# A change to a kernel

A Trainium2 kernel in raw Bass. Each change is traced through the code before it is run; then its result is given, and at the end why.

## The inputs

From the reference program:

~~~python
kernel_name = 'mk_conv_preact_d4_conv_nchw128_r2_cf0417'
~~~

The reference program's inputs, by name, type and shape:

~~~text
x: float32 [4, 64, 128, 128]
L0_conv_gn_w: float32 [64]
L0_conv_gn_b: float32 [64]
L0_conv_w1: float32 [64, 64]
L0_conv_b1: float32 [64]
L0_conv_w2: float32 [64, 64]
L0_conv_b2: float32 [64]
L1_conv_w_d: float32 [64, 64, 9]
L1_conv_b_d: float32 [64]
L1_conv_w_u: float32 [64, 64, 9]
L1_conv_b_u: float32 [64]
L1_conv_w_r: float32 [64, 64, 9]
L1_conv_b_r: float32 [64]
L1_conv_w_l: float32 [64, 64, 9]
L1_conv_b_l: float32 [64]
L2_conv_kernel_td: float32 [64, 1, 9, 64]
L2_conv_kernel_dt: float32 [64, 1, 9, 64]
L2_conv_kernel_lr: float32 [64, 1, 9, 64]
L2_conv_kernel_rl: float32 [64, 1, 9, 64]
L3_conv_qkv_w: float32 [192, 64]
L3_conv_qkv_b: float32 [192]
L3_conv_o1_w: float32 [64, 64]
L3_conv_o1_b: float32 [64]
L3_conv_o2_w: float32 [64, 64]
L3_conv_o2_b: float32 [64]
L3_conv_kln_w: float32 [8, 1, 8]
L3_conv_kln_b: float32 [8, 1, 8]
L3_conv_vln_w: float32 [8, 1, 8]
L3_conv_vln_b: float32 [8, 1, 8]
~~~

## The kernel

This version passes the check below. Parts that the changes do not touch are left out, as marked.

~~~python
import math
import numpy as np
import concourse.bass as bass
from concourse import mybir
from contextlib import ExitStack
def build_program(nc, D, out):
    F32, F32R = mybir.dt.float32, mybir.dt.float32r
    ALU, ACT, AX = mybir.AluOpType, mybir.ActivationFunctionType, mybir.AxisListType
    B, C, H, W = 4, 64, 128, 128
    P = 2 * C
    HALF = W // 2
    ROW = B * HALF
    PAIRS = H // 2
    TAPS2 = 5
    PADDED = HALF + 4
    EDGE = 2
    TAP_ORDER = (2, 1, 3, 0, 4)
    CR = 8
    CHUNKS = H // CR
    NT = CR * HALF
    WH = HALF // 2
    RING_ROWS = 64
    LATE_W = WH // 2
    STRIPE_ROWS = 16
    STREAMS = 2 * H // STRIPE_ROWS
    TURN_PARTS = 4
    QUADS, LAST_QUADS = 32, 2
    UNITS = QUADS
    ADDS = B * (QUADS - LAST_QUADS) + 2 * LAST_QUADS
    LATE_ADDS = 2 * LAST_QUADS
    WARM_STATS, WARM_BLOCK, WARM_SWEEP, WARM_TURN = 4, 5, 4, 16
    SUMMED = (2, 3)
    EPS = 1e-5
    HEADS, HD = 8, 8
    HU = HD - 1
    KVN = 2 * HEADS * HU
    PARTS = NT // P
    KV_COLS = PARTS * KVN
    GROUPS = 2 * PARTS * 2 * HEADS
    KV_TILES = B * CHUNKS
    KV_BANKS, KV_SLOTS = 3, 4
    GRAM_LAG, SCALE_LAG = 4, 2
    N_PIX = H * W
    sweeps = []
    for layer in (0, 1):
        sweeps += [(layer, "H", False), (layer, "H", True), (layer, "W", False), (layer, "W", True)]
    NS = len(sweeps)
    ctx = ExitStack()
    with ctx:
        def sb(name, shape, dt=F32):
            return ctx.enter_context(nc.sbuf_tensor(name, shape, dt))
        def sem(name):
            return ctx.enter_context(nc.semaphore(name))
        state = sb("state", [P, H, 2, B, WH])
        state_b = state[:].rearrange("p (hp s) g b w -> p hp s g b w", s=2)
# ... lines 56 to 58 left out
        stripe_a = sb("stripe_a", [P, STRIPE_ROWS * B * WH])
        stripe_b = sb("stripe_b", [P, STRIPE_ROWS * B * WH])
        stripes = [s_[:].rearrange("p (r b w) -> p r b w", b=B, w=WH) for s_ in (stripe_a, stripe_b)]
        x_row = [[sb(f"x_row{c}{k}", [P, 2, PADDED]) for k in range(2)] for c in range(2)]
        biased_row = sb("biased_row", [P, 2, B, HALF])
        turn_ring = sb("turn_ring", [P, 2, 2, 2, 2, WH])
        w_taps = sb("w_taps", [P, 2, 2, TAPS2, P])
        sweep_bias = sb("sweep_bias", [P, NS])
        sweep_nbias = sb("sweep_nbias", [P, NS])
        gmats = sb("gmats", [P, 2, P])
        vecs = sb("vecs", [P, 6])
        stats = sb("stats", [P, B, CHUNKS, 6])
        quad_bn = stats[:].rearrange("p b j s -> p (b j) s").rearrange("p (b z) s -> p b z s", b=2)
# ... lines 72 to 89 left out
        def in_ring(n):
            ring[0] += n
            assert ring[0] <= RING_ROWS * B * WH
            return ring[1][:, ring[0] - n:ring[0]]
# ... lines 94 to 121 left out
        bq = sb("bq", [C, 1])
        q_col = sb("q_col", [C, B])
        v_o1 = sb("v_o1", [P, 2, C])
        BANK = 512
        pair = [ctx.enter_context(nc.psum_tensor(f"banks{2 * i}_{2 * i + 1}", [P, 2 * BANK], F32)) for i in range(4)]
        bank = [pair[i // 2][:, (i % 2) * BANK:(i % 2 + 1) * BANK] for i in range(8)]
        resid, resid_rows = D["resid"], D["resid_rows"]
        x_loaded = [sem(f"x_loaded{j}") for j in range(CHUNKS)]
        consts_loaded = sem("consts_loaded")
        memory_set = sem("memory_set")
        small_operand_ready = sem("small_operand_ready")
        small_product_done = sem("small_product_done")
        variance_ready = sem("variance_ready")
# ... lines 135 to 142 left out
        ffn_added = sem("ffn_added")
        row_ready = [sem(f"row_ready{c}") for c in range(2)]
        row_stored = [sem(f"row_stored{c}") for c in range(2)]
        conv_done = [sem(f"conv_done{c}") for c in range(2)]
        biased_row_ready = sem("biased_row_ready")
        taps_loaded = [sem(f"taps_loaded{k}") for k in range(2)]
        pair_turned = [sem(f"pair_turned{k}") for k in range(2)]
        resid_stored = sem("resid_stored")
        resid_turned = sem("resid_turned")
        chunk_stored = [sem(f"chunk_stored{j}") for j in range(CHUNKS)]
        late_loaded = sem("late_loaded")
        stripe_loaded = [sem(f"stripe_loaded{k}") for k in range(2)]
        resid_added = sem("resid_added")
        last_added = sem("last_added")
# ... lines 157 to 164 left out
        shift_ready = sem("shift_ready")
        ffn_squares_summed = sem("ffn_squares_summed")
        squares_summed = sem("squares_summed")
        halves_crossed = [sem(f"halves_crossed{j}") for j in range(CHUNKS)]
# ... lines 169 to 173 left out
        kv_done = sem("kv_done")
# ... lines 175 to 188 left out
        block = ctx.enter_context(nc.Block())
        STEPS = H - 1
        def quad_at(z):
            if z < 16:
                return 1, slice(z * 8, z * 8 + 8), slice(0, WH)
            if z < 24:
                return 0, slice((z - 16) * 16, (z - 15) * 16), slice(16, 32)
            if z < 28:
                return 0, slice((z - 24) * 32, (z - 23) * 32), slice(8, 16)
            lo = 4 if z < 30 else 0
            return 0, slice(z % 2 * 64, z % 2 * 64 + 64), slice(lo, lo + 4)
        def quad_cells(z, b):
            g, rows_, ws = quad_at(z)
            return state[:, rows_, g, b, ws]
        def quad_residual(z, b):
            g, rows_, ws = quad_at(z)
            if z >= 24:
                return late_res[:, rows_, b, ws]
            at = rows_.start % STRIPE_ROWS
            return stripes[quad_stream(z) % 2][:, at:at + rows_.stop - rows_.start, b, ws]
        def quad_stream(z):
            return z // 2 if z < 16 else z - 8
        def steps_before(z):
            return STEPS if z >= 30 else (64, 96, 112, 120)[(z >= 16) + (z >= 24) + (z >= 28)] - 1
        def added_through(layer, z, b):
            return ADDS * layer + (B * z + b + 1 if z < QUADS - LAST_QUADS else B * (QUADS - LAST_QUADS) + 2 * (z - QUADS + LAST_QUADS) + b - 1)
        def due_after(z):
            return 2 * z + (3 if z < 16 else 4)
        def hbase(n):
            return sum(STEPS + (0 if rev else 1) for _, _, rev in sweeps[:n])
        def row_count(n):
            return STEPS * n
        def row_of(rev, i, k):
            return (H - 1 - k) - 2 * i if rev else 2 * i + k
        def tile_of(j, b):
            return half_rows[:, bass.ts(j, 2 * CR), b, :]
        def by_halves(ap):
            return ap.rearrange("p b (g w) -> p g b w", g=2)
        def cells(n, images, i, k, g):
            _, along, rev = sweeps[n]
            if along == "H":
                return state[:, row_of(rev, i, k), :, images, :]
            s = (1 - k) if rev else k
            w = (HALF - 1 - g * WH) - i if rev else i - g * WH if g else i
            return state_b[:, :, s, g, images, w].rearrange("p h b -> p b h")
        def half_of(q, b):
            at = (q + b) % 2
            return slice(at * C, (at + 1) * C)
        def halves(n, i):
            return 1 - i // WH if sweeps[n][2] else i // WH
        def as_cells(n, ap):
            return by_halves(ap) if sweeps[n][1] == "H" else ap
        def slot(n, k):
            return (k + 1) % 2 if sweeps[n][2] else k
        @block.sync
        def _(sp):
            for j in range(CHUNKS):
                sp.dma_start(state[:, j * CR:(j + 1) * CR, :, :, :].rearrange("p r g b w -> p r (g b w)"),
                             D["x"][:, j * CR:(j + 1) * CR, :]).then_inc(x_loaded[j], 16)
            def load_taps(n):
                if n >= 2:
                    sp.wait_ge(conv_done[1], STEPS * (n - 1))
                sp.dma_start(w_taps[:, n % 2, :, :, :], D["taps"][n]).then_inc(taps_loaded[n % 2], 16)
            sp.wait_ge(memory_set, 17)
            load_taps(0)
            with sp.Fori(0, CHUNKS) as j:
                sp.wait_ge(ffn_added, j * B + B)
                sp.dma_start(resid_rows[:, bass.ts(j, CR * 2 * B * WH)],
                             state[:].rearrange("p (j r) g b w -> p j (r g b w)", r=CR)[:, j, :]).then_inc(resid_stored, 16)
            load_taps(1)
            def turn_residual(hp):
                def block(images, q, r, to_q, to_s):
                    old = resid_rows.rearrange("(q c) (hp r g b w) -> q r hp c g b w", q=2, r=2, g=2, b=B, w=WH)
                    new = resid.rearrange("hp (q c) s (g b w) -> q s hp c g b w", q=2, g=2, b=B)
                    for g in range(2):
                        sp.dma_start(new[to_q, to_s, hp, :, g, images, :].rearrange("hp c b w -> hp c (b w)"),
                                     old[q, r, hp, :, g, images, :].rearrange("hp c b w -> hp c (b w)")).then_inc(resid_turned, 16)
                for q in range(2):
                    for r in range(2):
                        block(slice(0, 2), q, r, r, q)
                        block(slice(2, 4), q, r, q, q ^ r)
            sp.wait_ge(resid_stored, 16 * CHUNKS)
            for part in range(TURN_PARTS):
                turn_residual(slice(part * PAIRS // TURN_PARTS, (part + 1) * PAIRS // TURN_PARTS))
            for layer in (0, 1):
                n = 4 * layer + 1
                sp.wait_ge(row_stored[0], STEPS * n + 1)
                sp.wait_ge(turn_seeded, layer + 1)
                def turn(m, k):
                    hp = m * -2 + (PAIRS - 1 - k)
                    for s in range(2):
                        for q in range(2):
                            sp.dma_start(state_b[q * C:(q + 1) * C, hp, s, :, 0:2, :],
                                         turn_ring[s * C:(s + 1) * C, k, q, :, :, :]).then_inc(pair_turned[k], 16)
                turn(0, 0)
                sp.wait_ge(row_stored[0], STEPS * n + 3)
                turn(0, 1)
                load_taps(n + 1)
                with sp.Fori(1, PAIRS // 2) as m:
                    for k in range(2):
                        sp.wait_ge(row_stored[0], m * 4 + (STEPS * n + 2 * k + 1))
                        turn(m, k)
                load_taps(n + 2)
# ... lines 292 to 298 left out
                def load_stripe(q):
                    if q >= 2:
                        sp.wait_ge(resid_added, added_through(layer, 2 * (q - 2) + 1 if q < 10 else q + 6, B - 1))
                    at, g = q % (H // STRIPE_ROWS) * STRIPE_ROWS, 0 if q >= H // STRIPE_ROWS else 1
                    for s in range(2):
                        sp.dma_start(stripes[q % 2].rearrange("p (hp s) b w -> p hp s (b w)", s=2)[:, :, s, :],
                                     resid.rearrange("hp p s n -> p hp s n")
                                     [:, at // 2:(at + STRIPE_ROWS) // 2, s, g * B * WH:(g + 1) * B * WH]).then_inc(stripe_loaded[q % 2], 16)
                def store_half(hp, g, done):
                    for s in range(2):
                        sp.dma_start(resid.rearrange("hp p s n -> p hp s n")[:, hp, s, g * B * WH:(g + 1) * B * WH],
                                     state_b[:, hp, s, g, :, :].rearrange("p hp b w -> p hp (b w)")).then_inc(done, 16)
                def store_upper(q):
                    sp.wait_ge(resid_added, added_through(layer, 2 * q + 1, B - 1))
                    hp = slice(q * STRIPE_ROWS // 2, (q + 1) * STRIPE_ROWS // 2)
                    store_half(hp, 1, upper_stored)
                def cross(hp, g, done):
                    def block(images, q, s, from_q, from_s):
                        sp.dma_start(state_b[q * C:(q + 1) * C, hp, s, g, images, :].rearrange("c hp b w -> c hp (b w)"),
                                     resid.rearrange("hp (r c) s (g b w) -> r c hp s g b w", r=2, g=2, b=B)
                                     [from_q, :, hp, from_s, g, images, :].rearrange("c hp b w -> c hp (b w)")).then_inc(done, 16)
                    for k in range(2):
                        block(slice(0, 2), k, 1 - k, 1 - k, k)
                        block(slice(2, 4), 1, k, 1, 1 - k)
# ... lines 323 to 339 left out
                if layer == 0:
# ... lines 341 to 344 left out
                    for q in range(H // STRIPE_ROWS):
                        cross(slice(q * STRIPE_ROWS // 2, (q + 1) * STRIPE_ROWS // 2), 1, upper_crossed)
                    sp.wait_ge(resid_added, ADDS)
                    sp.wait_ge(last_added, LATE_ADDS)
                    first, rest = slice(0, 1), slice(1, CR // 2)
                    store_half(first, 0, first_stored)
# ... lines 351 to 356 left out
                    for j in range(1, CHUNKS + 1):
                        if j < CHUNKS:
                            store_half(slice(j * CR // 2, (j + 1) * CR // 2), 0, chunk_stored[j])
                        sp.wait_ge(chunk_stored[j - 1], 32)
                        cross(rest if j == 1 else slice((j - 1) * CR // 2, j * CR // 2), 0, halves_crossed[j - 1])
                    load_taps(5)
            with sp.Fori(0, CHUNKS) as j:
                sp.wait_ge(ffn_added, j * B + (B * CHUNKS + B))
                sp.dma_start(out[:, bass.ts(j, CR * ROW)], state[:].rearrange("p (j r) g b w -> p j (r g b w)", r=CR)[:, j, :]
                             ).then_inc(out_stored, 16)
            sp.wait_ge(out_stored, 16 * CHUNKS)
        @block.gpsimd
        def _(pool):
# ... lines 370 to 380 left out
            nc.gpsimd.memset(ones[:].bitcast(F32), 1.0).then_inc(memory_set, 1)
            pool.wait_ge(memory_set, 13)
            for row in (0, C // 2, C, C + C // 2):
                nc.gpsimd.memset(picks[row:row + 1, :].bitcast(F32), 1.0).then_inc(memory_set, 1)
            pool_steps = [0]
            def pool_done(ins):
                pool_steps[0] += 1
                ins.then_inc(pool_link, 1)
                pool.wait_ge(pool_link, pool_steps[0])
# ... lines 390 to 401 left out
            def tails(n):
                slot_ = n % KV_SLOTS
                pool.wait_ge(deviation_ready, n + 1)
                if n >= KV_SLOTS:
                    pool.wait_ge(gram_done, n - KV_SLOTS + 1)
                tail = gram_kv[:, slot_, :, :, :, HU]
                nc.gpsimd.tensor_scalar(tail, sdev[:, slot_, :].rearrange("p (u v h) -> p u v h", v=2, h=HEADS),
                                        EPS, None, ALU.add).then_inc(tails_ready, 1)
                pool.wait_ge(tails_ready, n + 1)
                nc.gpsimd.tensor_tensor(dprod[:, slot_, :].rearrange("p (u h) -> p u h", h=HEADS),
                                        tail[:, :, 0, :], tail[:, :, 1, :], ALU.mult).then_inc(scale_product_ready, 1)
            def scale_x(layer):
                base = B * CHUNKS * layer
                pool.wait_ge(coefs_ready, 5 if layer else 1)
                for j in range(CHUNKS):
                    for b in range(layer, B):
                        pool.wait_ge(ffn_up_done, base + j * B + b + 1)
                        xs = half_rows[:, j * 2 * CR:(j + 1) * 2 * CR, b, :]
                        nc.gpsimd.tensor_scalar(xs, xs, a1[:, b:b + 1], cb[:, b:b + 1], ALU.mult,
                                                ALU.add).then_inc(x_scaled_by_pool, 1)
            scale_x(0)
            def scale_first_row(layer):
                pool.wait_ge(coefs_ready, 2 + layer)
                for c in range(2):
                    pool.wait_ge(row_ready[c], hbase(4 * layer) + 1)
                for b in range(B):
                    xs = state[:, 0, :, b, :]
                    nc.gpsimd.tensor_scalar(xs, xs, gn_a[:, b:b + 1], gn_c[:, b:b + 1], ALU.mult, ALU.add).then_inc(first_row_scaled, 1)
            def add_residual(layer):
                for z in range(QUADS):
                    for c in range(2):
                        pool.wait_ge(row_stored[c], STEPS * (4 * layer + 3) + steps_before(z))
                    if z < 24:
                        q = quad_stream(z)
                        pool.wait_ge(stripe_loaded[q % 2], 32 * (STREAMS // 2 * layer + q // 2 + 1))
                    else:
                        pool.wait_ge(late_loaded, 16 * 16 * (layer + 1))
                    for b in range(0 if z < QUADS - LAST_QUADS else 2, B):
                        nc.gpsimd.tensor_tensor(quad_cells(z, b), quad_cells(z, b), quad_residual(z, b), ALU.add).then_inc(resid_added, 1)
# ... lines 441 to 448 left out
                def store(i, k):
                    pool.wait_ge(row_ready[1], i * 2 + (hbase(n) + k))
                    row = x_row[1][slot(n, k)]
                    for blk, at in ((low, row_of(True, i, k)), (high, row_of(True, i, 1 - k))):
                        if k == 0 and blk == high:
                            pool.wait_ge(biased_row_ready, i * 2 + (row_count(n) + 1))
                        last = nc.gpsimd.tensor_copy(state[blk, at, :, 2:4, :],
                                                     by_halves(row[blk, :, 2:2 + HALF]))
                    last.then_inc(row_stored[1], 1)
# ... lines 458 to 474 left out
        def _(act):
# ... lines 476 to 491 left out
            def root(k):
                act.wait_ge(variance_ready, k)
                nc.scalar.activation(gn_t[:, 1, :], gn_var[:], ACT.Sqrt, bias=eps_t[:]).then_inc(root_ready, 1)
            root(1)
            root(2)
            def ffn(layer, func):
                base = B * CHUNKS * layer
                act.wait_ge(coefs_ready, 5 if layer else 1)
                def tile(j, b):
                    t = j * B + (b + base)
                    act.wait_ge(ffn_up_done, t + 1)
                    nc.scalar.activation(hid[:, b, :], bank[b], func, bias=ffn1_b[:, b:b + 1]).then_inc(hidden_ready, 1)
                def scale(j):
                    xs = tile_of(j, 0)
                    nc.scalar.activation(xs, xs, ACT.Identity, scale=a1[:, 0:1], bias=cb[:, 0:1]).then_inc(x_scaled, 1)
                def square(j, b):
                    act.wait_ge(ffn_added, j * B + b + 1)
                    act.wait_ge(shift_ready, 1)
                    if not isinstance(j, int) or j > 1:
                        act.wait_ge(ffn_squares_summed, j * 2 + (b - 5))
                    nc.scalar.activation(sq[:, b - 2, 0:NT].rearrange("p (r w) -> p r w", w=WH), tile_of(j, b), ACT.Square,
                                         bias=minus_shift[:, b:b + 1], accum_out=sums[:, 1, b, bass.ds(j, 1)]
                                         ).then_inc(ffn_squares_summed, 1)
                def chunk(j, squares):
                    tile(j, 0)
                    tile(j, 1)
                    if layer:
                        scale(j)
                    if squares:
                        square(j + -1, 2)
                    tile(j, 2)
                    if squares:
                        square(j + -1, 3)
                    tile(j, 3)
                chunk(0, False)
                if layer == 0:
                    chunk(1, False)
                    chunk(2, True)
                with act.Fori(1 if layer else 3, CHUNKS) as j:
                    chunk(j, layer == 0)
                if layer == 0:
                    for b in (2, 3):
                        square(CHUNKS - 1, b)
            ffn(0, ACT.Relu)
            def rows(n):
                layer, along, rev = sweeps[n]
                first, start = n % 4 == 0, row_count(n)
                if first:
                    root(3 + layer)
                    act.wait_ge(coefs_ready, 2 + layer)
                    if layer == 0:
                        act.wait_ge(resid_stored, 16 * CHUNKS)
                    else:
                        act.wait_ge(upper_crossed, 64 * H // STRIPE_ROWS)
                        act.wait_ge(first_crossed, 64)
                if n % 4 == 2:
                    for k in range(2):
                        act.wait_ge(pair_turned[k], 64 * (PAIRS // 2) * (layer + 1))
                    act.wait_ge(row_stored[1], STEPS * n)
                elif n % 4 != 0:
                    act.wait_ge(row_stored[0], STEPS * n)
                    act.wait_ge(row_stored[1], STEPS * n)
                def row(i, k, g):
                    if first:
# ... lines 556 to 563 left out
                if first:
                    for b in range(B):
                        if layer and b % 2 == 0:
                            act.wait_ge(row_stored[b // 2], STEPS * n)
                        last = nc.scalar.activation(x_row[b // 2][0][:, b % 2, 2:2 + HALF].rearrange("p (g w) -> p g w", g=2),
                                                    state[:, 0, :, b, :], ACT.Identity, scale=gn_a[:, b:b + 1], bias=gn_c[:, b:b + 1])
# ... lines 570 to 574 left out
                if n % 4 == 1:
                    nc.scalar.activation(turn_ring[:, 0, 1, :, :, :], state[:, H - 1, :, 0:2, :], ACT.Copy).then_inc(turn_seeded, 1)
                def next_row(i, k, g=0):
                    for c in range(2):
                        act.wait_ge(row_ready[c], i * 2 + (hbase(n) + k - 2 + (0 if rev else 1)))
                        if (c == 0 or n % 4 != 1) and (not isinstance(i, int) or STEPS * n + k):
                            act.wait_ge(row_stored[c], i * 2 + (STEPS * n + k - 2))
                    row(i, k, g)
                if n == 0:
                    next_row(1, 0)
                    next_row(1, 1)
                if n == 4:
                    for j in range(CHUNKS):
                        act.wait_ge(halves_crossed[j], 64)
                        with act.Fori(max(j * CR // 2, 1), (j + 1) * CR // 2) as i:
                            for k in range(2):
                                next_row(i, k)
                elif n % 4 == 3:
                    with act.Fori(1, WH) as i:
                        for k in range(2):
                            next_row(i, k, halves(n, 1))
                    for i in range(WH, PAIRS):
                        for k in range(2):
                            next_row(i, k, halves(n, WH))
                            for z in range(QUADS - LAST_QUADS):
                                if due_after(z) + 1 >= 2 * (i - WH) + k >= due_after(z):
                                    quad_moments(layer, z, 2 + 2 * (i - WH) + k - due_after(z))
                else:
                    for start, stop in ((2 if n == 0 else 1, WH), (WH, PAIRS)):
                        with act.Fori(start, stop) as i:
                            for k in range(2):
                                next_row(i, k, halves(n, start))
            def quad_sum(layer, z, b):
                at = 2 * QUADS * layer + 2 * z + b - 2
                act.wait_ge(resid_added, added_through(layer, z, b))
                if at >= 4:
                    act.wait_ge(quad_summed, at - 3)
                    act.wait_ge(squares_summed, at - 3 - (2 if z == 1 else 0))
                src = quad_cells(z, b)
                nc.scalar.activation(bank[2 + b][:, z % 2 * 256:z % 2 * 256 + 256].rearrange("p (r w) -> p r w", w=src.shape[-1]),
                                     src, ACT.Identity, accum_out=sums[:, 0, b, z:z + 1]).then_inc(quad_summed, 1)
            def quad_square(layer, z, b):
                at = 2 * QUADS * layer + 2 * z + b - 2
                if at >= 4:
                    act.wait_ge(squares_summed, at - 3)
                act.wait_ge(shift_ready, layer + 2)
                src = quad_cells(z, b)
                nc.scalar.activation(bank[4 + b][:, z % 2 * 256:z % 2 * 256 + 256].rearrange("p (r w) -> p r w", w=src.shape[-1]),
                                     src, ACT.Square, bias=minus_shift[:, b:b + 1],
                                     accum_out=sums[:, 1, b, z:z + 1]).then_inc(squares_summed, 1)
            def quad_moments(layer, z, b):
                quad_sum(layer, z, b)
                if z == 1 and b == 3:
                    for z0 in range(2):
                        quad_square(layer, z0, 2)
                        quad_square(layer, z0, 3)
                elif z > 1:
                    quad_square(layer, z, b)
            def last_quads(layer):
                for z in range(QUADS - LAST_QUADS, QUADS):
                    for b in (2, 3):
                        quad_moments(layer, z, b)
# ... lines 637 to 645 left out
            def kv_banks(n):
                return pair[n % KV_BANKS][:].rearrange("p (q n) -> p q n", q=2)[:, :, 0:KV_COLS]
            def kv_square(n):
                act.wait_ge(kv_done, n + 1)
                if n >= 2:
                    act.wait_ge(group_sums_ready, n - 1)
                nc.scalar.activation(sq[:, n % 2, :].rearrange("p (q n) -> p q n", q=2), kv_banks(n), ACT.Square).then_inc(kv_squared, 1)
            def kv_root(n):
                act.wait_ge(group_sums_ready, n + 1)
                if n >= KV_SLOTS:
                    act.wait_ge(tails_ready, n - KV_SLOTS + 1)
                nc.scalar.activation(sdev[:, n % KV_SLOTS, :], ssum[:, n % KV_SLOTS, :], ACT.Sqrt, scale=1.0 / HU).then_inc(deviation_ready, 1)
            def kv_copy(n):
                if n >= KV_SLOTS:
                    act.wait_ge(gram_done, n - KV_SLOTS + 1)
                nc.scalar.activation(gram_kv[:, n % KV_SLOTS, :, :, :, 0:HU].rearrange("p (q t) v h e -> p q (t v h) e", q=2),
                                     kv_banks(n).rearrange("p q (g e) -> p q g e", e=HU), ACT.Copy).then_inc(kv_copied, 1)
# ... lines 663 to 672 left out
        def _(pe):
            steps = [0]
            def stat_product(g, cols):
                steps[0] += 1
                pe.wait_ge(small_operand_ready, steps[0])
                nc.tensor.matmul(bank[7][:, 0:cols.shape[-1]], gmats[:, g, :], cols, start=True, stop=True).then_inc(small_product_done, 1)
            def keep_warm(products):
                for _ in range(products):
                    nc.tensor.matmul(bank[5][:, 0:P], gmats[:, 0, :], ones[:].bitcast(F32), start=True, stop=True)
            pe.wait_ge(consts_loaded, 16 * 9)
            stat_product(0, mv[:, :, 0])
            stat_product(0, gn_t[:, 3, :])
            stat_product(1, gn_t[:, 2, :])
            keep_warm(WARM_STATS)
            steps[0] += 1
            pe.wait_ge(small_operand_ready, steps[0])
            nc.tensor.matmul(bank[7][:, 0:B], ffn1_w[:], aff[:, 1, :], start=True, stop=True).then_inc(small_product_done, 1)
            keep_warm(WARM_BLOCK)
            def ffn(layer):
                base = B * CHUNKS * layer
                pe.wait_ge(coefs_ready, 5 if layer else 1)
                def up(j, b):
                    for q in range(2):
                        src, dst = slice(q * C, (q + 1) * C), half_of(q, b)
                        last = nc.tensor.matmul(bank[b][dst], ffn1_s[src, b, src],
                                                half_rows[src, j * 2 * CR:(j + 1) * 2 * CR, b, :], start=True, stop=True)
                    last.then_inc(ffn_up_done, 1)
                def down(j, b):
                    pe.wait_ge(hidden_ready, base + j * B + b + 1)
                    if j:
                        pe.wait_ge(ffn_added, base + (j - 1) * B + b + 1)
                    for q in range(2):
                        src, dst = half_of(q, b), slice(q * C, (q + 1) * C)
                        last = nc.tensor.matmul(bank[B + b][dst], ffn2_w[src, layer, src], hid[src, b, :], start=True, stop=True)
                    last.then_inc(ffn_down_done, 1)
                for j in range(CHUNKS):
                    for first in (0, 2):
                        up(j, first)
                        up(j, first + 1)
                        if first:
                            down(j, 0)
                            down(j, 1)
                        elif j:
                            down(j - 1, 2)
                            down(j - 1, 3)
                down(CHUNKS - 1, 2)
                down(CHUNKS - 1, 3)
            ffn(0)
            def conv(n, c, k, hcount):
                par, src = slot(n, k), slot(n, 1 - k)
                out_ps = bank[2 * c + par][:, 0:2 * HALF].rearrange("p (b w) -> p b w", b=2)
                halves_of = [slice(q * C, (q + 1) * C) for q in range(2)]
                weights = w_taps[:, n % 2, 1 if c and not par else 0]
                crossed = c and par
                def product(inner, r, s, start, stop):
                    lo, hi = (0, HALF) if start else (max(0, EDGE - s), min(HALF, HALF + EDGE - s))
                    return nc.tensor.matmul(out_ps[halves_of[1 - r if crossed else r], :, lo:hi], weights[inner, s, halves_of[r]],
                                            x_row[c][src][inner, :, s + lo:s + hi], start=start, stop=stop)
                def whole_taps(starting):
                    for at in range(TAPS2 - 1):
                        for r in range(2):
                            if c == 0 and r and at == TAPS2 - 2:
                                pe.wait_ge(row_ready[1], hcount)
                            last = product(slice(0, P), r, TAP_ORDER[at] if at < TAPS2 - 2 else (0, TAPS2 - 1)[r],
                                           starting and at == 0, not starting and at == TAPS2 - 2)
                    return last
                def single_taps(starting):
                    for r, s in enumerate((TAPS2 - 1, 0)):
                        last = product(halves_of[1 - r if c and not par else r], r, s, starting, not starting)
                    return last
                if c == 0:
                    pe.wait_ge(row_ready[0], hcount)
                    whole_taps(True)
                    last = single_taps(False)
                else:
                    single_taps(True)
                    last = whole_taps(False)
                last.then_inc(conv_done[c], 1)
            def sweep(n):
                rev = sweeps[n][2]
                before = hbase(n) + (0 if rev else 1)
                pe.wait_ge(taps_loaded[n % 2], 16 * (n // 2 + 1))
                for c in range(2):
                    conv(n, c, 1, before)
                with pe.Fori(1, PAIRS) as i:
                    for k in range(2):
                        for c in range(2):
                            conv(n, c, k, i * 2 + (before + k - 1))
# ... lines 761 to 770 left out
            def operands():
                steps[0] += 1
                pe.wait_ge(small_operand_ready, steps[0])
            pe.wait_ge(weights_folded, 1)
            pe.wait_ge(basis_ready, 1)
            for b in range(B):
                at = bank[4][:, b * KVN:(b + 1) * KVN].rearrange("p (g e) -> p g e", e=HU)
# ... lines 778 to 842 left out
            def link(ins):
                chain[0] += 1
                ins.then_inc(dve_link, 1)
                dve.wait_ge(dve_link, chain[0])
            gp, gq, rt = [0], [0], [0]
            def to_pe(ins):
                ins.then_inc(small_operand_ready, 1)
                gq[0] += 1
                dve.wait_ge(small_product_done, gq[0])
            def rsqrt(dst, var):
                nc.vector.tensor_copy(gn_var[:], var).then_inc(variance_ready, 1)
                rt[0] += 1
                dve.wait_ge(root_ready, rt[0])
                link(nc.vector.reciprocal(dst, gn_t[:, 1, :]))
            def from_bn_stats():
                for b in range(B):
                    ins = nc.vector.bn_aggr(mv[:, b, :], stats[:, b, :, :].rearrange("p j s -> p (j s)"))
                to_pe(ins)
            def group_norm():
                link(nc.vector.tensor_copy(gn_mean[:], bank[7][:, 0:B]))
                link(nc.vector.tensor_tensor(gn_t[:, 0, :], mv[:, :, 0], gn_mean[:], ALU.subtract))
                link(nc.vector.tensor_tensor(gn_t[:, 0, :], gn_t[:, 0, :], gn_t[:, 0, :], ALU.mult))
                to_pe(nc.vector.tensor_tensor(gn_t[:, 3, :], gn_t[:, 0, :], mv[:, :, 1], ALU.add))
                rsqrt(gn_a[:], bank[7][:, 0:B])
                link(nc.vector.scalar_tensor_tensor(gn_c[:], gn_mean[:], -1.0, gn_a[:], ALU.mult, ALU.mult))
# ... lines 868 to 899 left out
            def ffn(layer, with_stats):
                base = B * CHUNKS * layer
                def add(j, b, summed):
                    if layer and b == 0:
                        dve.wait_ge(x_scaled, j + 1)
                    else:
                        dve.wait_ge(x_scaled_by_pool, j * (B - layer) + (B * CHUNKS * layer + b + 1 - layer))
                    dve.wait_ge(ffn_down_done, j * B + (base + b + 1))
                    xs = tile_of(j, b)
                    ps = bank[B + b].rearrange("p (r w) -> p r w", w=WH)
                    if summed:
                        nc.vector.scalar_tensor_tensor(xs, ps, 1.0, xs, ALU.mult, ALU.add,
                                                       accum_out=sums[:, 0, b, bass.ds(j, 1)]).then_inc(ffn_added, 1)
                        return
                    nc.vector.tensor_tensor(xs, ps, xs, ALU.add).then_inc(ffn_added, 1)
                    if with_stats:
                        dve.wait_ge(ffn_added, j * B + (base + b + 1))
                        nc.vector.bn_stats(stats[:, b, j, :], xs).then_inc(dve_link, 1)
                if not with_stats:
                    with dve.Fori(0, CHUNKS) as j:
                        for b in range(B):
                            add(j, b, False)
                    return
                for b in range(B):
                    add(0, b, False)
                chain[0] += B
                dve.wait_ge(dve_link, chain[0])
                for b in SUMMED:
                    ins = nc.vector.bn_aggr(mv[:, b, :], stats[:, b, 0, :])
                link(ins)
                nc.vector.tensor_scalar(minus_shift[:, 2:4], mv[:, 2:4, 0], -1.0, None, ALU.mult).then_inc(shift_ready, 1)
                link(nc.vector.tensor_scalar(first_tile[:], mv[:, 2:4, :].rearrange("p b s -> p s b"), 1.0 / CHUNKS, None, ALU.mult))
                with dve.Fori(1, CHUNKS) as j:
                    for b in range(B):
                        add(j, b, b in SUMMED)
                chain[0] += (CHUNKS - 1) * (B - len(SUMMED))
                dve.wait_ge(dve_link, chain[0])
                for b in range(B):
                    if b not in SUMMED:
                        nc.vector.bn_aggr(mv[:, b, :], stats[:, b, :, :].rearrange("p j s -> p (j s)"))
                dve.wait_ge(ffn_added, B * CHUNKS)
                dve.wait_ge(ffn_squares_summed, len(SUMMED) * (CHUNKS - 1))
                means = gn_t[:, 2:4, 2:4]
                link(nc.vector.tensor_reduce(means, sums[:, :, 2:4, 1:CHUNKS], axis=AX.X, op=ALU.add))
                link(nc.vector.scalar_tensor_tensor(means, means, 1.0 / (CR * HALF * CHUNKS), first_tile[:], ALU.mult, ALU.add))
                nc.vector.tensor_copy(mv[:, 2:4, 0], gn_t[:, 2, 2:4])
                link(nc.vector.tensor_tensor(gn_t[:, 0, 2:4], gn_t[:, 2, 2:4], minus_shift[:, 2:4], ALU.add))
                link(nc.vector.tensor_tensor(gn_t[:, 0, 2:4], gn_t[:, 0, 2:4], gn_t[:, 0, 2:4], ALU.mult))
                to_pe(nc.vector.tensor_tensor(mv[:, 2:4, 1], gn_t[:, 3, 2:4], gn_t[:, 0, 2:4], ALU.subtract))
# ... lines 949 to 987 left out
                    def turned_pair(i, k, left):
                        if left is not None:
                            dve.wait_ge(pair_turned[k], left)
                        for r in range(2):
                            for c in range(2):
                                step(i, r, c, 0, k)
# ... lines 994 to 1020 left out
            def quad_stats(layer, z, b):
                if z < QUADS - LAST_QUADS:
                    dve.wait_ge(resid_added, added_through(layer, z, b))
                src = quad_cells(z, b)
                nc.vector.bn_stats(quad_bn[:, b, z, :], src).then_inc(quad_stats_done, 1)
# ... lines 1026 to 1082 left out
            def kv_sum(n):
                dve.wait_ge(kv_squared, n + 1)
                if n >= KV_SLOTS:
                    dve.wait_ge(deviation_ready, n - KV_SLOTS + 1)
                nc.vector.tensor_reduce(ssum[:, n % KV_SLOTS, :], sq[:, n % 2, :].rearrange("p (g e) -> p g e", e=HU),
                                        axis=AX.X, op=ALU.add).then_inc(group_sums_ready, 1)
            def kv_scale(n):
                slot_ = n % KV_SLOTS
                dve.wait_ge(scale_product_ready, n + 1)
                nc.vector.reciprocal(rkv[:, slot_, :], dprod[:, slot_, :]).then_inc(inverse_ready, 1)
                dve.wait_ge(inverse_ready, n + 1)
                dve.wait_ge(kv_copied, n + 1)
                v = gram_kv[:, slot_, :, 1, :, :]
                by = rkv[:, slot_, :].rearrange("p (u h) -> p u h", h=HEADS).unsqueeze(3).to_broadcast([P, 2 * PARTS, HEADS, HD])
                nc.vector.tensor_tensor(v, v, by, ALU.mult).then_inc(v_scaled, 1)
# ... lines 1098 to 1123 left out
def kernel(**inputs):
    import concourse.bacc as _bacc
    from concourse.bass_utils import run_bass_kernel_spmd as _run
    f = {k: np.ascontiguousarray(v) for k, v in inputs.items()}
    B, C, H, W = f["x"].shape
    arrays = {}
    x = f["x"].reshape(B, C, H, 2, W // 4, 2).transpose(5, 1, 2, 3, 0, 4).copy()
    x[:, :, 1::2, :, 2:4] = x[::-1, :, 1::2, :, 2:4].copy()
    arrays["x"] = x.reshape(2 * C, H, B * W // 2)
    l1 = [f[f"L1_conv_w_{d}"].transpose(1, 2, 0) for d in "durl"]
    l2 = [f[f"L2_conv_kernel_{d}"][:, 0].transpose(2, 1, 0) for d in ("td", "dt", "lr", "rl")]
    taps = np.zeros((8, 2, C, 2, 5, 2, C), np.float32)
    for n, t in enumerate(l1 + l2):
        for s in range(5):
            for q in range(2):
                for r in range(2):
                    for k, at in enumerate((2 * s + q - r, 2 * s + 1 - q - r)):
                        if 0 <= at <= 8:
                            taps[n, q, :, k, s, r, :] = t[:, at, :]
    arrays["taps"] = taps.reshape(8, 2 * C, 2, 5, 2 * C)
    zero = np.zeros((C,), np.float32)
    arrays["sbias"] = np.stack([np.tile(f[f"L1_conv_b_{d}"], 2) for d in "durl"] + [np.tile(zero, 2)] * 4, axis=1)
    arrays["w1t"] = f["L0_conv_w1"].T
    arrays["w2t"] = f["L0_conv_w2"].T
    arrays["o2t"] = f["L3_conv_o2_w"].T
    arrays["vecs"] = np.stack([np.tile(f[n], 2) for n in ("L0_conv_gn_w", "L0_conv_gn_b", "L0_conv_b1", "L0_conv_b2",
# ... lines 1150 to 1162 left out
    arrays["ln_pat"] = np.stack([weight * 1.0 - (same & (e < 7) & (i == 7)), same & (e == 7)], axis=1).astype(np.float32)
    arrays["gmask"] = (np.arange(2 * C)[:, None] // 8 == np.arange(2 * C)[None, :] // 8).astype(np.float32)
    arrays["gmats"] = np.stack([(ch[:, None] // g == ch[None, :] // g) / (2.0 * g) for g in (2, 8)]).astype(np.float32)
    arrays = {f"{k}_in": np.ascontiguousarray(v) for k, v in arrays.items()}
    nc = _bacc.Bacc("TRN2", target_bir_lowering=False, num_devices=1)
    D = {k[:-3]: nc.dram_tensor(k, v.shape, mybir.dt.from_np(v.dtype), kind="ExternalInput").ap() for k, v in arrays.items()}
    D["resid_rows"] = nc.dram_tensor("resid_rows", (2 * C, H * B * W // 2), mybir.dt.float32).ap()
    D["resid"] = nc.dram_tensor("resid", (H // 2, 2 * C, 2, B * W // 2), mybir.dt.float32).ap()
    out = nc.dram_tensor("out_y", (2 * C, H * B * W // 2), mybir.dt.float32, kind="ExternalOutput").ap()
    build_program(nc, D, out)
    r = _run(nc, [arrays], core_ids=[0])
    y = r.results[0]["out_y"].reshape(2, C, H // 2, 2, 2, B, W // 4).copy()
    y[:, :, :, 1, :, 2:4] = y[::-1, :, :, 1, :, 2:4].copy()
    return np.ascontiguousarray(y.transpose(5, 1, 2, 0, 4, 6, 3)).reshape(B, C, H, W)
~~~

## The check

Each version is built for the chip and then run in the instruction-level simulator with its race detector on. The run must end, and the outputs must be finite and agree with the reference within bounds. A version can fail by a data race, a semaphore race, a deadlock, NaN or inf, wrong values, a read of memory that it has not written, or a refusal by the build. The simulator fills memory that was never written with NaN and refuses most reads of bytes that still belong to an earlier tile.

## Change 1, to the kernel above

~~~diff
--- before.py
+++ after.py
@@ -24,6 +24,7 @@
     STRIPE_ROWS = 16
     STREAMS = 2 * H // STRIPE_ROWS
     TURN_PARTS = 4
+    SWAP_LAG = 2
     QUADS, LAST_QUADS = 32, 2
     UNITS = QUADS
     ADDS = B * (QUADS - LAST_QUADS) + 2 * LAST_QUADS
@@ -62,7 +63,7 @@
         x_row = [[sb(f"x_row{c}{k}", [P, 2, PADDED]) for k in range(2)] for c in range(2)]
         biased_row = sb("biased_row", [P, 2, B, HALF])
         turn_ring = sb("turn_ring", [P, 2, 2, 2, 2, WH])
-        w_taps = sb("w_taps", [P, 2, 2, TAPS2, P])
+        w_taps = sb("w_taps", [P, 2, 2, 2 * TAPS2, C])
         sweep_bias = sb("sweep_bias", [P, NS])
         sweep_nbias = sb("sweep_nbias", [P, NS])
         gmats = sb("gmats", [P, 2, P])
@@ -125,7 +126,8 @@
         BANK = 512
         pair = [ctx.enter_context(nc.psum_tensor(f"banks{2 * i}_{2 * i + 1}", [P, 2 * BANK], F32)) for i in range(4)]
         bank = [pair[i // 2][:, (i % 2) * BANK:(i % 2 + 1) * BANK] for i in range(8)]
-        resid, resid_rows = D["resid"], D["resid_rows"]
+        resid = D["resid"]
+        resid_rows = nc.dram_tensor("resid_rows", (P, H * ROW), F32).ap()
         x_loaded = [sem(f"x_loaded{j}") for j in range(CHUNKS)]
         consts_loaded = sem("consts_loaded")
         memory_set = sem("memory_set")
@@ -147,7 +149,9 @@
         biased_row_ready = sem("biased_row_ready")
         taps_loaded = [sem(f"taps_loaded{k}") for k in range(2)]
         pair_turned = [sem(f"pair_turned{k}") for k in range(2)]
-        resid_stored = sem("resid_stored")
+        rows_kept = [sem(f"rows_kept{j}") for j in range(CHUNKS)]
+        rows_swapped = [sem(f"rows_swapped{j}") for j in range(CHUNKS)]
+        last_rows_kept = sem("last_rows_kept")
         resid_turned = sem("resid_turned")
         chunk_stored = [sem(f"chunk_stored{j}") for j in range(CHUNKS)]
         late_loaded = sem("late_loaded")
@@ -248,13 +252,32 @@
             def load_taps(n):
                 if n >= 2:
                     sp.wait_ge(conv_done[1], STEPS * (n - 1))
-                sp.dma_start(w_taps[:, n % 2, :, :, :], D["taps"][n]).then_inc(taps_loaded[n % 2], 16)
+                for k in range(2):
+                    for q in range(2):
+                        at = 1 if q == k else 0
+                        sp.dma_start(w_taps[q * C:(q + 1) * C, n % 2, k, at:at + 9, :], D["taps"][n]).then_inc(taps_loaded[n % 2], 16)
             sp.wait_ge(memory_set, 17)
             load_taps(0)
-            with sp.Fori(0, CHUNKS) as j:
-                sp.wait_ge(ffn_added, j * B + B)
-                sp.dma_start(resid_rows[:, bass.ts(j, CR * 2 * B * WH)],
-                             state[:].rearrange("p (j r) g b w -> p j (r g b w)", r=CR)[:, j, :]).then_inc(resid_stored, 16)
+            def swap_back(j, odd, done):
+                view = resid_rows.rearrange("p (hp r g b w) -> p hp r g b w", r=2, g=2, b=B, w=WH)
+                hp = slice(j * CR // 2, (j + 1) * CR // 2)
+                for q in range(2):
+                    into, frm = slice(q * C, (q + 1) * C), slice((1 - q) * C, (2 - q) * C)
+                    for g in range(2):
+                        sp.dma_start(state_b[into, hp, odd, g, 2:4, :].rearrange("c hp b w -> c hp (b w)"),
+                                     view[frm, hp, odd, g, 2:4, :].rearrange("c hp b w -> c hp (b w)")).then_inc(done, 16)
+            for j in range(CHUNKS + SWAP_LAG):
+                if j < CHUNKS:
+                    sp.wait_ge(ffn_added, j * B + B)
+                    sp.dma_start(resid_rows[:, j * CR * ROW:(j + 1) * CR * ROW],
+                                 state[:, j * CR:(j + 1) * CR, :, :, :].rearrange("p r g b w -> p (r g b w)")).then_inc(rows_kept[j], 16)
+                if j >= SWAP_LAG:
+                    sp.wait_ge(rows_kept[j - SWAP_LAG], 16)
+                    if j == SWAP_LAG:
+                        sp.wait_ge(shift_ready, 1)
+                    else:
+                        sp.wait_ge(ffn_squares_summed, 2 * (j - SWAP_LAG))
+                    swap_back(j - SWAP_LAG, 1, rows_swapped[j - SWAP_LAG])
             load_taps(1)
             def turn_residual(hp):
                 def block(images, q, r, to_q, to_s):
@@ -266,8 +289,7 @@
                 for q in range(2):
                     for r in range(2):
                         block(slice(0, 2), q, r, r, q)
-                        block(slice(2, 4), q, r, q, q ^ r)
-            sp.wait_ge(resid_stored, 16 * CHUNKS)
+                        block(slice(2, 4), q, r, q ^ r, q)
             for part in range(TURN_PARTS):
                 turn_residual(slice(part * PAIRS // TURN_PARTS, (part + 1) * PAIRS // TURN_PARTS))
             for layer in (0, 1):
@@ -360,6 +382,16 @@
                         sp.wait_ge(chunk_stored[j - 1], 32)
                         cross(rest if j == 1 else slice((j - 1) * CR // 2, j * CR // 2), 0, halves_crossed[j - 1])
                     load_taps(5)
+            sp.wait_ge(resid_added, 2 * ADDS)
+            sp.wait_ge(last_added, 2 * LATE_ADDS)
+            for half in range(2):
+                cols = slice(half * H // 4, (half + 1) * H // 4)
+                sp.dma_start(resid_rows.rearrange("p (hp s n) -> p hp s n", s=2, n=ROW)[:, cols, 1, :],
+                             state_b[:, cols, 1, :, :, :].rearrange("p hp g b w -> p hp (g b w)")).then_inc(last_rows_kept, 16)
+            sp.wait_ge(last_rows_kept, 32)
+            sp.wait_ge(kv_done, KV_TILES)
+            for j in range(CHUNKS):
+                swap_back(j, 1, rows_swapped[j])
             with sp.Fori(0, CHUNKS) as j:
                 sp.wait_ge(ffn_added, j * B + (B * CHUNKS + B))
                 sp.dma_start(out[:, bass.ts(j, CR * ROW)], state[:].rearrange("p (j r) g b w -> p j (r g b w)", r=CR)[:, j, :]
@@ -413,6 +445,8 @@
             def scale_x(layer):
                 base = B * CHUNKS * layer
                 pool.wait_ge(coefs_ready, 5 if layer else 1)
+                if layer:
+                    pool.wait_ge(last_rows_kept, 32)
                 for j in range(CHUNKS):
                     for b in range(layer, B):
                         pool.wait_ge(ffn_up_done, base + j * B + b + 1)
@@ -497,6 +531,8 @@
             def ffn(layer, func):
                 base = B * CHUNKS * layer
                 act.wait_ge(coefs_ready, 5 if layer else 1)
+                if layer:
+                    act.wait_ge(last_rows_kept, 32)
                 def tile(j, b):
                     t = j * B + (b + base)
                     act.wait_ge(ffn_up_done, t + 1)
@@ -540,7 +576,7 @@
                     root(3 + layer)
                     act.wait_ge(coefs_ready, 2 + layer)
                     if layer == 0:
-                        act.wait_ge(resid_stored, 16 * CHUNKS)
+                        act.wait_ge(rows_swapped[0], 64)
                     else:
                         act.wait_ge(upper_crossed, 64 * H // STRIPE_ROWS)
                         act.wait_ge(first_crossed, 64)
@@ -583,10 +619,10 @@
                 if n == 0:
                     next_row(1, 0)
                     next_row(1, 1)
-                if n == 4:
+                if n % 4 == 0:
                     for j in range(CHUNKS):
-                        act.wait_ge(halves_crossed[j], 64)
-                        with act.Fori(max(j * CR // 2, 1), (j + 1) * CR // 2) as i:
+                        act.wait_ge(halves_crossed[j] if n else rows_swapped[j], 64)
+                        with act.Fori(max(j * CR // 2, 1 if n else 2), (j + 1) * CR // 2) as i:
                             for k in range(2):
                                 next_row(i, k)
                 elif n % 4 == 3:
@@ -600,7 +636,7 @@
                                 if due_after(z) + 1 >= 2 * (i - WH) + k >= due_after(z):
                                     quad_moments(layer, z, 2 + 2 * (i - WH) + k - due_after(z))
                 else:
-                    for start, stop in ((2 if n == 0 else 1, WH), (WH, PAIRS)):
+                    for start, stop in ((1, WH), (WH, PAIRS)):
                         with act.Fori(start, stop) as i:
                             for k in range(2):
                                 next_row(i, k, halves(n, start))
@@ -692,6 +728,8 @@
                 base = B * CHUNKS * layer
                 pe.wait_ge(coefs_ready, 5 if layer else 1)
                 def up(j, b):
+                    if layer and b == 2:
+                        pe.wait_ge(rows_swapped[j], 128)
                     for q in range(2):
                         src, dst = slice(q * C, (q + 1) * C), half_of(q, b)
                         last = nc.tensor.matmul(bank[b][dst], ffn1_s[src, b, src],
@@ -726,7 +764,7 @@
                 crossed = c and par
                 def product(inner, r, s, start, stop):
                     lo, hi = (0, HALF) if start else (max(0, EDGE - s), min(HALF, HALF + EDGE - s))
-                    return nc.tensor.matmul(out_ps[halves_of[1 - r if crossed else r], :, lo:hi], weights[inner, s, halves_of[r]],
+                    return nc.tensor.matmul(out_ps[halves_of[1 - r if crossed else r], :, lo:hi], weights[inner, 2 * s + 1 - r, :],
                                             x_row[c][src][inner, :, s + lo:s + hi], start=start, stop=stop)
                 def whole_taps(starting):
                     for at in range(TAPS2 - 1):
@@ -751,7 +789,7 @@
             def sweep(n):
                 rev = sweeps[n][2]
                 before = hbase(n) + (0 if rev else 1)
-                pe.wait_ge(taps_loaded[n % 2], 16 * (n // 2 + 1))
+                pe.wait_ge(taps_loaded[n % 2], 64 * (n // 2 + 1))
                 for c in range(2):
                     conv(n, c, 1, before)
                 with pe.Fori(1, PAIRS) as i:
@@ -1127,20 +1165,10 @@
     f = {k: np.ascontiguousarray(v) for k, v in inputs.items()}
     B, C, H, W = f["x"].shape
     arrays = {}
-    x = f["x"].reshape(B, C, H, 2, W // 4, 2).transpose(5, 1, 2, 3, 0, 4).copy()
-    x[:, :, 1::2, :, 2:4] = x[::-1, :, 1::2, :, 2:4].copy()
-    arrays["x"] = x.reshape(2 * C, H, B * W // 2)
+    arrays["x"] = f["x"].reshape(B, C, H, 2, W // 4, 2).transpose(5, 1, 2, 3, 0, 4).reshape(2 * C, H, B * W // 2)
     l1 = [f[f"L1_conv_w_{d}"].transpose(1, 2, 0) for d in "durl"]
     l2 = [f[f"L2_conv_kernel_{d}"][:, 0].transpose(2, 1, 0) for d in ("td", "dt", "lr", "rl")]
-    taps = np.zeros((8, 2, C, 2, 5, 2, C), np.float32)
-    for n, t in enumerate(l1 + l2):
-        for s in range(5):
-            for q in range(2):
-                for r in range(2):
-                    for k, at in enumerate((2 * s + q - r, 2 * s + 1 - q - r)):
-                        if 0 <= at <= 8:
-                            taps[n, q, :, k, s, r, :] = t[:, at, :]
-    arrays["taps"] = taps.reshape(8, 2 * C, 2, 5, 2 * C)
+    arrays["taps"] = np.stack(l1 + l2)
     zero = np.zeros((C,), np.float32)
     arrays["sbias"] = np.stack([np.tile(f[f"L1_conv_b_{d}"], 2) for d in "durl"] + [np.tile(zero, 2)] * 4, axis=1)
     arrays["w1t"] = f["L0_conv_w1"].T
@@ -1166,11 +1194,9 @@
     arrays = {f"{k}_in": np.ascontiguousarray(v) for k, v in arrays.items()}
     nc = _bacc.Bacc("TRN2", target_bir_lowering=False, num_devices=1)
     D = {k[:-3]: nc.dram_tensor(k, v.shape, mybir.dt.from_np(v.dtype), kind="ExternalInput").ap() for k, v in arrays.items()}
-    D["resid_rows"] = nc.dram_tensor("resid_rows", (2 * C, H * B * W // 2), mybir.dt.float32).ap()
     D["resid"] = nc.dram_tensor("resid", (H // 2, 2 * C, 2, B * W // 2), mybir.dt.float32).ap()
     out = nc.dram_tensor("out_y", (2 * C, H * B * W // 2), mybir.dt.float32, kind="ExternalOutput").ap()
     build_program(nc, D, out)
     r = _run(nc, [arrays], core_ids=[0])
-    y = r.results[0]["out_y"].reshape(2, C, H // 2, 2, 2, B, W // 4).copy()
-    y[:, :, :, 1, :, 2:4] = y[::-1, :, :, 1, :, 2:4].copy()
+    y = r.results[0]["out_y"].reshape(2, C, H // 2, 2, 2, B, W // 4)
     return np.ascontiguousarray(y.transpose(5, 1, 2, 0, 4, 6, 3)).reshape(B, C, H, W)
~~~

### Trace

1. The diff, in order.
 - `SWAP_LAG` is new.
 - `w_taps` becomes [P,2,2,10,64].
 - `resid_rows` is declared inside the builder.
 - `resid_stored` gives way to `rows_kept[16]`, `rows_swapped[16]` and `last_rows_kept`.
 - `load_taps` issues four DMAs.
 - SP stores 16 chunks and calls `swap_back` on odd rows of images 2:4.
 - `turn_residual` changes its second block and loses its wait.
 - SP gains a second keep and swap before the output.
 - Pool and ACT wait on `last_rows_kept`; ACT sweep 0 waits on `rows_swapped[j]`.
 - PE `up` waits for 128; the tap index is `2 * s + 1 - r`; the taps wait uses 64.
 - The host sends plain x and plain taps, and drops its swap of y.

2. Tap space and counts. The old free size is 2·2·5·128 = 2560 fp32, and the new one is 2·2·10·64 = 2560. Each load makes four increments of 16, so 64 per load; sweep 0 waits for 64, sweep 2 for 128, sweep 6 for 256. Reloading half n % 2 still waits for `conv_done[1]` at STEPS·(n-1), the end of sweep n-2. Source [64,9,64] fits destination `[64, at:at+9, 64]`.

3. Are tap values equal? Slot = 2s+1-r. Old k=0 tap is 2s+q-r = slot-1+q: q=0 starts at slot 1, q=1 at slot 0. Old k=1 tap is slot-q: q=0 starts at slot 0, q=1 at slot 1. The line `at = 1 if q == k else 0` gives exactly this.

4. Is an unwritten slot read as NaN? Unwritten are k=0: q=0 slot 0, q=1 slot 9; k=1: q=0 slot 9, q=1 slot 0. `whole_taps` uses s=2,1,3, slots 2 to 7, then s=0 with r=0 (slot 1) and s=4 with r=1 (slot 8), all written on both halves. `single_taps` uses r=0, s=4 (slot 9) and r=1, s=0 (slot 0). With k=0, inner is half r: slot 9 on q=0, slot 0 on q=1, both written. With k=1 (c and not par), inner is 1-r: slot 9 on q=1, slot 0 on q=0, both written. The host's old zeros are never needed.

5. First swap, timing. CHUNKS = 16, so SP runs j = 0..17. At j=2 it waits `rows_kept[0]` at 16, then `shift_ready` 1. Chunk 0 is read by the keep DMA and by DVE `bn_stats`; `shift_ready` follows `dve.wait_ge(dve_link, chain[0])`, which covers all four `bn_stats`. At j=3, chunk 1 needs squares (1,2) and (1,3): the wait is 2. At j=10, chunk 8: 16. At j=17, chunk 15: 30, and ACT produces 15·2 = 30, the last pair after its loop. The Trainium skill states that ScalarE's queue is strict FIFO, so the count names the oldest squares. DVE's adds on the chunk are covered by `ffn_added` 4j+4 awaited two trips earlier. The up matmul and Pool scaling precede those adds.

6. Could the keep DMA and swap collide? The keep of chunk j reads all of it and the swap overwrites part; the Trainium skill says only the full 16 means all data of a DMA has landed, and SP waits for exactly 16 on a semaphore private to that chunk. The swap reads its source from DRAM, so the two half exchanges do not disturb each other. Destination and source are both [64, 4, 64], with partitions in dim 0 and b·w contiguous.

7. Removed `resid_stored` waits. `turn_residual` reads all of `resid_rows`; SP has by then waited on `rows_kept[0..15]`, so the data is there. ACT formerly waited for all stores; now `rows_swapped[0]` at 64 (4 DMAs) precedes rows 0 to 7, including Pool's `scale_first_row` on row 0, ordered through `row_ready`. The loop then does j=0 as Fori(2,4), j=1 as Fori(4,8), j=15 as Fori(60,64), each after `rows_swapped[j]`. Row stores into chunk j follow its row steps; the interior of `row` and `step` is partly left out. Swaps of chunk 15 touch only its own rows while early rows run.

8. Layout after the first swap. Plain x has half q = column parity. The FFN is per pixel and the `gmats` product averages both halves, so statistics survive. The swap produces half = q^r for images 2:4, the old input layout. For the residual, the old stored half h meant parity h^r and went to half h, s = h^r. Now stored q is parity: half q^r, s = q, as `block(slice(2, 4), q, r, q ^ r, q)` says.

9. Second keep. SP waits `resid_added` 2·124 and `last_added` 2·4, the same form as layer 0's full-state wait. `cols` are 0:32 and 32:64 of 64 row pairs, index s=1, n=256 = g·b·w; source and destination shapes are [128,32,256]. Earlier swap reads of `resid_rows` finished before the end of ACT's sweep 0. The turn reads are covered by whichever wait precedes the first read of `resid`; that line is left out.

10. Who writes state during this keep? Pool `scale_x(1)` and ACT `scale` of image 0 wait for 32; DVE's adds follow both. PE reading images 0 and 1 meanwhile is read against read.

11. Second swap against readers. It writes images 2:4, s=1. `kv_done` at KV_TILES = 4·16 = 64 covers the KV matmul reads. ACT `quad_square` also reads these cells; PE waits `weights_folded` and `basis_ready` before the projection. The folding lines are left out, but normalised weights need those moments. PE `up(j,2)` waits 64+64 = 128, and `up(j,3)` follows on PE. Pool scaling of images 2 and 3 waits `ffn_up_done`, then DVE, then the output DMA, so each write comes after the swap.

12. Could phase two counts satisfy phase one's wait? ACT consumes all 64s in sweep 0, long before SP can see 2·ADDS, so the increments are separated. Is there a cycle? SP needs adds and `kv_done`, neither of which needs `rows_swapped` 128; ACT and Pool need only `last_rows_kept`, which needs adds. The PE wait stands after the KV products. No cycle appears.

13. Final layout. At the end images 2:4 have s = column parity, half = s^r. Exchanging halves at s=1 gives half = r, what the removed host line did. The per-pixel FFN and output transpose then agree. The 16 net extra semaphores stand against the 256 on the core by the Trainium skill, of which some are reserved; the total cannot be formed here.

14. Weighing. No fault was found. The riskiest access is the second swap's overwrite of state while other engines may still read it; `sp.wait_ge(kv_done, KV_TILES)` closes it, together with `pe.wait_ge(rows_swapped[j], 128)`. The remaining doubt lies in unseen folding and residual waits. The forecast is a pass.

Verdict before the run: it passes the check (chance of passing: 87 in 100).

### Result

The version passed the check. It also gave the right result on a Trainium2 chip.

## Why change 1 passed

A near version failed with a data race:

~~~text
RaceCondition: Single-core race (core 0)
READ(state) without proper synchronization with prior op WRITE(state) which is DVE instruction #4936, but this READ is only synchronized with DVE instructions through #4935. The current op is SDMA packets on HWDGE queue of SP (qSPDynamicHW) engines 0,1,2,3,4,5,6,7,8,9,10,11,12,13,14,15 (#950 on engine 0).
Prior Instruction I-14342 : DVE TensorTensor wait:S[late_loaded]>=512 out=[dt.float32@state_set:[[32768, 128], [256, 64], [1, 4]]] in=[dt.float32@state_set:[[32768, 128], [256, 64], [1, 4]], dt.float32@res_set:[[8192, 128], [64, 64], [1, 4]]] op=AluOpType.add  update:S[last_added]++1
[cut]
~~~

From that version to this one:

~~~diff
--- before.py
+++ after.py
@@ -384,6 +384,5 @@
                     load_taps(5)
             sp.wait_ge(resid_added, 2 * ADDS)
-            for c in range(2):
-                sp.wait_ge(row_stored[c], STEPS * NS)
+            sp.wait_ge(last_added, 2 * LATE_ADDS)
             for half in range(2):
                 cols = slice(half * H // 4, (half + 1) * H // 4)
@@ -447,4 +446,6 @@
                 base = B * CHUNKS * layer
                 pool.wait_ge(coefs_ready, 5 if layer else 1)
+                if layer:
+                    pool.wait_ge(last_rows_kept, 32)
                 for j in range(CHUNKS):
                     for b in range(layer, B):
@@ -531,4 +532,6 @@
                 base = B * CHUNKS * layer
                 act.wait_ge(coefs_ready, 5 if layer else 1)
+                if layer:
+                    act.wait_ge(last_rows_kept, 32)
                 def tile(j, b):
                     t = j * B + (b + base)
~~~

The most fragile new read is the second keep. It reads every odd row of `state`, all four images, right after the residual adds, and two engines do those adds. Pool increments `resid_added`, but for the last two quads `range(0 if z < QUADS - LAST_QUADS else 2, B)` leaves images 0 and 1 out. ADDS is 4·30 + 2·2 = 124, so `sp.wait_ge(resid_added, 2 * ADDS)` is met at 248 with those adds uncounted. They run on DVE and increment `last_added`, 4 per layer. `sp.wait_ge(last_added, 2 * LATE_ADDS)`, at 8, orders them before the keep.

The near version waited instead for `row_stored[c]` at `STEPS * NS`. Those counts mark row stores of the sweeps, which precede the adds of the last two quads. The message shows the gap. A DVE TensorTensor add waits `late_loaded` at 512 = 16·16·2, so it belongs to layer 1. It writes 64 rows of 4 columns, the shape of quads 30 and 31. It increments `last_added`, and the SP DMA read is synchronized with DVE only through #4935, one instruction before #4936.

The deciding rule comes from the code's counts and the message: a reader must be ordered after the writes of each engine that writes the bytes.

Tap slots, chunk swaps and the final layout agree with the old host arrays. The chip run was also right.

The trace in hindsight. The forecast was right. Step 9 names the deciding wait, `last_added` at 2·4, but accepts it as "the same form as layer 0's full-state wait" and never says that the 248 of `resid_added` leaves out DVE's adds. Step 14 ranks another access as riskiest.

Step 13 is false: "The 16 net extra semaphores". The diff adds 16 + 16 + 1 = 33 and removes 1, so 32 net.

Steps 7, 9 and 11 rested partly on left-out lines: `row` and `step`, the wait before the first read of `resid`, and the folding of the weights. The pass settles them for the simulator's ordering, and the chip run gave right values.

To carry over. When a DMA is added that reads a whole buffer after work shared between engines, list which engine writes each slice and check that the reader is ordered after each engine's last write there, not only after a count from an earlier stage.
